# A change to a kernel

A Trainium2 kernel in raw Bass. Each change is traced through the code before it is run; then its result is given, and at the end why.

## The inputs

The reference program's inputs, by name, type and shape:

~~~text
x: float32 [2, 256, 512]
ctx_4096: float32 [2, 512, 512]
mask_BxSxS2_ff0: float32 [2, 256, 512]
g_xattn: float32 [4]
g_ffn: float32 [4]
L0_xattn_x1_scale: float32 [1]
L0_xattn_x1_zp: float32 [1]
L0_xattn_x2_scale: float32 [1]
L0_xattn_x2_zp: float32 [1]
L0_ffn_W_org: float32 [512, 512]
L0_ffn_lora_down: float32 [8, 512, 64]
L0_ffn_lora_up: float32 [8, 64, 512]
L0_ffn_lora_keys: float32 [8, 128]
L0_ffn_Wq: float32 [128, 512]
L1_xattn_Wq: float32 [512, 4096]
L1_xattn_Wk: float32 [512, 1024]
L1_xattn_Wv: float32 [512, 1024]
L1_xattn_Wo: float32 [4096, 512]
L1_xattn_q_norm_w: float32 [128]
L1_xattn_k_norm_w: float32 [128]
L1_ffn_c1_w: float32 [16, 512]
L1_ffn_c2_w: float32 [1792, 16]
L1_ffn_w1: float32 [1792, 512]
L1_ffn_w2t: float32 [1792, 512]
L2_xattn_wq: float32 [512, 4096]
L2_xattn_wk: float32 [512, 1024]
L2_xattn_wv: float32 [512, 1024]
L2_xattn_wo: float32 [4096, 512]
L2_ffn_W: float32 [512, 512]
L2_ffn_b: float32 [512]
L2_ffn_A: float32 [4, 8, 512]
L2_ffn_Bm: float32 [4, 512, 8]
L2_ffn_Wr: float32 [4, 512]
L3_xattn_Wq: float32 [1536, 512]
L3_xattn_Wk: float32 [384, 512]
L3_xattn_Wv: float32 [384, 512]
L3_xattn_Wo: float32 [512, 1536]
L3_ffn_gate_w: float32 [513, 3]
L3_ffn_gate_b: float32 [3]
L3_ffn_w1: float32 [3, 512, 512]
L3_ffn_b1: float32 [3, 512]
L3_ffn_w2: float32 [3, 512, 512]
L3_ffn_b2: float32 [3, 512]
~~~

## The kernel

This version passes the check below. Parts that the changes do not touch are left out, as marked.

~~~python
from contextlib import ExitStack
import numpy as np
import concourse.bass as bass
from concourse import mybir
F32 = mybir.dt.float32
BF16 = mybir.dt.bfloat16
ALU = mybir.AluOpType
ACT = mybir.ActivationFunctionType
AX = mybir.AxisListType
P = 128
D = 512
DC = D // P
# ... lines 13 to 32 left out
class Core:
    def __init__(self, nc, ctx):
# ... lines 35 to 40 left out
        self.xT = [self.sb(f"x_normed_T_{part}", [P, DC, TOK], BF16) for part in ("hi", "lo")]
        self.ctxT = [self.sb(f"context_T_{part}", [P, DC, NB * SC], BF16) for part in ("hi", "lo")]
# ... lines 43 to 187 left out
                ln.vector_norm(dve)
                dve.wait_ge(loaded_small, 32)
                link(dve.reciprocal(inv[:], qs[:, 0:4:2]))
                link(dve.tensor_scalar(cz[:], qs[:, 1:4:2], -1.0, 128.0, ALU.mult, ALU.add))
                link(dve.tensor_scalar(kcc[:], cz[:, 0:1], cz[:, 1:2], float(SC), ALU.mult, ALU.mult))
                dve.wait_ge(gates_done, 1)
                link(dve.tensor_scalar(gss[:], qs[:, 0:1], qs[:, 2:3], c.gates[:, 0:1], ALU.mult, ALU.mult))
                for t in range(NT):
                    ln.wait_normed(dve, t + 1)
                    link(dve.tensor_scalar(q1f[:], c.xn[:, t, :], inv[:, 0:1], qs[:, 1:2], ALU.mult, ALU.add))
                    link(dve.tensor_scalar(q1f[:], q1f[:], ROUND, -ROUND, ALU.add, ALU.add))
                    link(dve.tensor_scalar(q1f[:], q1f[:], 0.0, 255.0, ALU.max, ALU.min))
                    dve.tensor_scalar(q1[:, t, :], q1f[:], -128.0, 0.0, ALU.add, ALU.add,
                                      accum_out=rs[:, t:t + 1]).then_inc(q1_done, 1)
                    dve.wait_ge(q1_done, t + 1)
                    link(dve.tensor_scalar(rs2[:, t:t + 1], rs[:, t:t + 1], cz[:, 1:2], None, ALU.mult))
                dve.wait_ge(loaded_ctx, 16)
                for k in range(NB * KT):
                    v = q2f[:, k, :]
                    link(dve.tensor_scalar(v, ctx_nat[:, k, :], inv[:, 1:2], qs[:, 3:4], ALU.mult, ALU.add))
                    link(dve.tensor_scalar(v, v, ROUND, -ROUND, ALU.add, ALU.add))
                    link(dve.tensor_scalar(v, v, 0.0, 255.0, ALU.max, ALU.min))
                    dve.tensor_scalar(q2[:, k, :], v, -128.0, None, ALU.add).then_inc(q2_done, 1)
                for b in range(NB):
                    dve.wait_ge(colsum_done, b + 1)
                    dve.tensor_scalar(csb[:, b, :], c.bank(4 + b), cz[:, 0:1], kcc[:, 0:1],
                                      ALU.mult, ALU.add).then_inc(colsum_saved, 1)
                dve.wait_ge(colsum_saved, NB)
                for t in range(NT):
                    dve.wait_ge(prod_done, t + 1)
                    link(dve.scalar_tensor_tensor(tmp[:, t, :], c.bank(t), rs2[:, t:t + 1],
                                                  csb[:, t // 2, :], ALU.add, ALU.add))
                    dve.scalar_tensor_tensor(c.x[:, t, :], tmp[:, t, :], gss[:, 0:1], c.x[:, t, :],
                                             ALU.mult, ALU.add).then_inc(x_done, 1)
            @block.tensor
            def _(pe):
                pe.wait_ge(ident_steps, 6)
                for d in range(DC):
                    for t in range(NT):
                        if d == 0:
                            pe.wait_ge(q1_done, t + 1)
                        last = pe.matmul(c.bank(d, P, at=t * P), q1[:, t, d * P:(d + 1) * P], c.ident16[:],
                                         start=True, stop=True)
                    last.then_inc(q1_turned, 1)
                for b in range(NB):
                    for k in range(KT):
                        pe.wait_ge(q2_done, b * KT + k + 1)
                        last = pe.matmul(c.bank(4 + b), c.ones16[:], q2[:, b * KT + k, :],
                                         start=k == 0, stop=k == KT - 1)
                    last.then_inc(colsum_done, 1)
                pe.wait_ge(q1T_done, DC)
                for t in range(NT):
                    for k in range(KT):
                        last = pe.matmul(c.bank(t), q1T[:, k, t * P:(t + 1) * P], q2[:, (t // 2) * KT + k, :],
                                         start=k == 0, stop=k == KT - 1)
                    last.then_inc(prod_done, 1)
class Attention:
    UNITS = 16
    LAG = 2
    PV = LAG + 4
    WO = PV + 4
    LAST = WO + 15 - UNITS
    def __init__(self, core, tag, gate, heads, hd, latents, norm=False, rope=False, mask=False):
        self.c, self.tag, self.gate, self.G, self.HD = core, tag, gate, heads, hd
        self.norm, self.rope, self.mask = norm, rope, mask
        self.NK = SC + (SQ if latents else 0)
        self.KB = self.NK // P
        self.TILES = -(-self.NK // BANK)
        self.PER = self.KB // self.TILES
# ... lines 257 to 269 stand in the diff
        self.ln = LayerNorm(core)
        J, T, G = len(self.jobs), self.TILES, self.G
        self.rots = sum(1 for n in names if n[0] != "V") if rope else 0
        signals = {
            "qkv_loaded": 16 * G, "wo_loaded": 16 * G, "extra_loaded": 16 * (2 * norm + 4 * rope + mask),
            "qkv_hi": 3 * G, "qkv_lo": 3 * G, "wo_hi": 4 * G, "wo_lo": 4 * G,
            "job_made": 2 * G * J, "job_raw": 2 * G * self.total["raw"], "job_act": 2 * G * self.total["act"], "job_dve": 2 * G * self.total["dve"],
            "job_pool": 2 * G * self.total["pool"], "ms_done": 4 * G * norm, "pow_done": 2 * G * norm,
            "rot_summed": 2 * G * self.rots, "scored": 16 * G, "max_done": 16 * G, "bias_done": 16 * G,
            "exp_done": 16 * G, "recip_done": 16 * G, "prob_done": 16 * G, "turned": 16 * G * T,
            "pT_hi": 16 * G * T, "pT_lo": 16 * G * T, "pv_done": 4 * G, "o_hi": 4 * G, "o_lo": 4 * G,
            "wo_made": 8 * G, "x_done": 8 * G}
        self.before, found = {}, []
        for n, per_layer in signals.items():
            sem, before = core.attention_sems.get(n) or (core.sem(f"attn_{n}"), 0)
            self.before[sem.name] = before
            core.attention_sems[n] = (sem, before + per_layer)
            found.append(sem)
        (self.qkv_loaded, self.wo_loaded, self.extra_loaded, self.qkv_hi, self.qkv_lo, self.wo_hi, self.wo_lo,
         self.job_made, self.job_raw, self.job_act, self.job_dve, self.job_pool, self.ms_done, self.pow_done, self.rot_summed,
         self.scored, self.max_done, self.bias_done, self.exp_done, self.recip_done, self.prob_done, self.turned,
         self.pT_hi, self.pT_lo, self.pv_done, self.o_hi, self.o_lo, self.wo_made, self.x_done) = found
    def need(self, eng, sem, g, per, more):
        if isinstance(g, int):
            if per * g + more > 0:
                eng.wait_ge(sem, self.before[sem.name] + per * g + more)
        else:
            assert per + more > 0
            eng.wait_ge(sem, g * per + (more + self.before[sem.name]))
    def has(self, g, per, more):
        return not isinstance(g, int) or 0 <= per * g + more < per * self.G
    def score_cols(self, s):
        at = (s % 2) * 2 * BANK
        return at, at + self.NK
    def count(self, engine, j):
        return sum(self.by[engine][:j])
    def job_bank(self, j):
        return 3 if self.TILES == 1 and j % 2 else 7
    def through(self, engine, ahead, j):
        return 2 * self.total[engine], ahead * self.total[engine] + self.count(engine, j + 1)
    def back(self, kinds, ahead, j, n):
        while n:
            ahead, j = (ahead, j - 1) if j else (ahead - 1, len(self.jobs) - 1)
            n -= self.names[j][0] in kinds
        return ahead, j
    def raw(self, ahead, j):
        return self.job_sb[(ahead * self.total["raw"] + self.count("raw", j)) % 2]
    def slot_jobs(self, g, s, after):
        half = s // 8
        if isinstance(g, int) and (g >= self.G or (g == self.G - 1 and half == 1)):
            return []
        return [(j, n, half + 1) for j, (n, at, late) in enumerate(self.jobs) if at == s % 8 and late == after]
    def last_jobs(self, g, s):
        return self.slot_jobs(g, s - 1, 0) + self.slot_jobs(g, s - 1, 1) if s % 8 else []
    def job_cols(self, name):
        return {"K0": (0, SC), "K1": (SC, self.NK), "Q0": (0, 2), "Q1": (2, 4), "R0": (0, SC),
                "R1": (SC, self.NK), "V0": (0, SC // P), "V1": (SC // P, self.KB)}[name]
    def bank7_before(self, g, s, place, job=0):
        shift = 0
        while True:
            place -= 1
            if place < 0:
                s, place = s - 1, 2
            if s < 0:
                s, shift = s + self.UNITS, shift - 1
            at = g + shift if isinstance(g, int) else g
            if isinstance(g, int) and at < 0:
                j = len(self.jobs) - 1
                while self.job_bank(j) != self.job_bank(job):
                    j -= 1
                return "job", j, 0
            if place == 1:
                n = (s - self.WO) // 2
                if self.wo_bank == 7 and s % 2 == 0 and self.has(at, 8, n):
                    return "wo", 8 * shift + n
            else:
                jobs = self.slot_jobs(at, s, place // 2)
                if jobs and self.job_bank(jobs[-1][0]) == self.job_bank(job):
                    return "job", jobs[-1][0], jobs[-1][2] + 2 * shift
    def wait_bank7(self, pe, g, last):
        if last[0] == "wo":
            self.need(pe, self.x_done, g, 8, last[1] + 1)
            return
        j, ahead = last[1:]
        if self.names[j] == "N":
            self.need(pe, self.ms_done, g, 4, 2 * ahead + 1)
            return
        if not self.by["raw"][j]:
            self.need(pe, self.job_dve, g, *self.through("dve", ahead, j))
        else:
            self.need(pe, self.job_raw, g, *self.through("raw", ahead, j))
    def pe_job(self, pe, g, ahead, j, name, last7):
        c, b = self.c, ahead % 2
        HD = self.HD
# ... lines 364 to 370 stand in the diff
            self.need(pe, self.job_dve, g, 2 * self.total["dve"],
                      ahead * self.total["dve"] + self.count("dve", self.names.index("N") + 1))
        wk, wv, wq = ([w[:, :, i * HD:n * HD] for w in self.qkv] for i, n in ((0, 1), (1, 2), (2, 6)))
        if name[0] == "K":
            lo, hi = self.job_cols(name)
            src = c.ctxT if name == "K0" else c.xT
            base = b * SC if name == "K0" else b * SQ
            for d in range(DC):
                last = three(pe, c.bank(self.job_bank(j), hi - lo, HD), [w[:, d, :] for w in wk],
                             [x[:, d, base:base + hi - lo] for x in src], d == 0, d == DC - 1)
        elif name[0] == "Q":
            for i, h in enumerate(range(*self.job_cols(name))):
                for d in range(DC):
                    last = three(pe, c.bank(self.job_bank(j), SQ, HD, at=i * SQ), [w[:, d, h * HD:(h + 1) * HD] for w in wq],
                                 [x[:, d, b * SQ:(b + 1) * SQ] for x in c.xT], d == 0, d == DC - 1)
        elif name[0] == "V":
            for i, k in enumerate(range(*self.job_cols(name))):
                src = c.ctxT if name == "V0" else c.xT
                at = b * SC + k * P if name == "V0" else b * SQ + i * P
                for d in range(DC):
                    last = three(pe, c.bank(self.job_bank(j), HD, at=i * HD), [x[:, d, at:at + P] for x in src],
                                 [w[:, d, :] for w in wv], d == 0, d == DC - 1)
        elif name == "N":
            for sem, e in ((self.job_act, "act"), (self.job_pool, "pool")):
                self.need(pe, sem, g, 2 * self.total[e], ahead * self.total[e] + self.count(e, j))
            for i in range(self.KB + 8):
                sq, at = (self.k_sq, i) if i < self.KB else (self.q_sq, i - self.KB)
                for part in (1, 2):
                    last = pe.matmul(c.bank(self.job_bank(j), 1, at=i), sq[part][:, at * P:(at + 1) * P], c.ones16[:, 0:1],
                                     start=part == 1, stop=part == 2)
        else:
            lo, hi = self.job_cols(name)
            for i, k in enumerate(range(lo // P, hi // P)):
                for part in range(2):
                    last = pe.matmul(c.bank(self.job_bank(j), P, at=i * P), self.r_parts[part][:, k:k + 1].to_broadcast([P, P]),
                                     c.ident16[:], start=part == 0, stop=part == 1)
        last.then_inc(self.job_made, 1)
    def pe_turn(self, pe, g, s, i):
        c, U, u = self.c, self.UNITS, s - self.LAG
        if self.has(g, U, u):
            if i == 0:
                self.need(pe, self.prob_done, g, U, u + 1)
            m = u * self.TILES + i
            self.need(pe, self.pT_hi, g, U * self.TILES, m - 1)
            self.need(pe, self.pT_lo, g, U * self.TILES, m - 1)
            for k in range(self.PER):
                kb = i * self.PER + k
                last = pe.transpose(c.bank(4 + m % 2, P, at=k * P), self.E[u % 4][:, kb * P:(kb + 1) * P], c.ident[:])
            last.then_inc(self.turned, 1)
    def pe_slot(self, pe, g, s, live):
        c, U = self.c, self.UNITS
        HD = self.HD
        if live:
            b, t, h = s // 8, s % 8 // 4, s % 4
            if s % 8 == 0:
                for sem, e in ((self.job_act, "act"), (self.job_dve, "dve"), (self.job_pool, "pool")):
                    if e != "dve" or self.norm or self.rope:
                        self.need(pe, sem, g, 2 * self.total[e], b * self.total[e] + self.count(e, self.names.index("V0")))
            self.need(pe, self.max_done if self.mask else self.exp_done, g, U, s - 1)
            lo, hi = self.score_cols(s)
            q = [w[0:HD, h, t * P:(t + 1) * P] for w in self.qT[b]]
            cuts = [lo] + [m for m in (BANK, 3 * BANK) if lo < m < hi] + [hi]
            for u, v in zip(cuts, cuts[1:]):
                last = three(pe, c.ps[:, u:v], q, [w[0:HD, u - lo:v - lo] for w in self.kT[b]], True, True)
            last.then_inc(self.scored, 1)
        for j, name, ahead in self.slot_jobs(g, s, 0):
            self.pe_job(pe, g, ahead, j, name, self.bank7_before(g, s, 0, j))
        self.pe_turn(pe, g, s, 0)
        q, piece = (s - self.PV) // 4, (s - self.PV) % 4
        if self.has(g, 4, q):
            if piece == 0:
                for sem in (self.pT_hi, self.pT_lo):
                    self.need(pe, sem, g, U * self.TILES, 4 * (q + 1) * self.TILES)
                self.need(pe, self.o_hi, g, 4, q)
                self.need(pe, self.o_lo, g, 4, q)
                if q % 2 == 0:
                    for sem, e in ((self.job_act, "act"), (self.job_pool, "pool")):
                        self.need(pe, sem, g, 2 * self.total[e], (q // 2 + 1) * self.total[e])
            v, pT = self.v[q % 4 // 2], self.pT[q % 2]
            steps = [(k, x, y) for k in range(self.KB) for x, y in ((0, 0), (0, 1), (1, 0))]
            for i in range(piece * len(steps) // 4, (piece + 1) * len(steps) // 4):
                k, x, y = steps[i]
                last = pe.matmul(c.bank(6, BANK, HD), v[x][:, k, :], pT[y][:, k, :],
                                 start=i == 0, stop=i == len(steps) - 1)
            if piece == 3:
                last.then_inc(self.pv_done, 1)
        if self.TILES == 2:
            self.pe_turn(pe, g, s, 1)
        n = (s - self.WO) // 2
        if s % 2 == 0 and self.has(g, 8, n):
            if self.wo_bank == 7:
                self.wait_bank7(pe, g, self.bank7_before(g, s, 1))
            else:
                self.need(pe, self.x_done, g, 8, n)
            if n % 2 == 0:
                self.need(pe, self.o_hi, g, 4, n // 2 + 1)
                self.need(pe, self.o_lo, g, 4, n // 2 + 1)
            if n // 2 % 4 == 0:
                self.need(pe, self.wo_hi, g, 4, 4 * (n // 8) + 2 * (n % 2) + 2)
                self.need(pe, self.wo_lo, g, 4, 4 * (n // 8) + 2 * (n % 2) + 2)
            for h in (2 * (n % 2), 2 * (n % 2) + 1):
                last = three(pe, c.bank(self.wo_bank), [o[0:HD, h * P:(h + 1) * P] for o in self.oT[n // 2 % 2]],
                             [w[0:HD, h, :] for w in self.wo], h % 2 == 0, h % 2 == 1)
            last.then_inc(self.wo_made, 1)
        for j, name, ahead in self.slot_jobs(g, s, 1):
# ... lines 476 to 482 stand in the diff
    def act_split_qkv(self, act, g, more, part):
# ... lines 484 to 490 stand in the diff
    def derived(self, name):
        return name[0] == "R" or (self.rope and name[0] in "KQ")
    def act_raw(self, act, g, ahead, j, name):
        if not self.by["raw"][j]:
            return
        self.need(act, self.job_made, g, 2 * len(self.jobs), ahead * len(self.jobs) + j + 1)
        ahead2, j2 = self.back("V" if self.rope else "KQV", ahead, j, 2)
        for sem, e in ((self.job_dve, "dve"), (self.job_pool, "pool")):
            if self.by[e][j2]:
                self.need(act, sem, g, *self.through(e, ahead2, j2))
        lo, hi = self.job_cols(name)
        n, parts = {"K": (hi - lo, self.HD), "Q": (BANK, self.HD), "V": ((hi - lo) * self.HD, P)}[name[0]]
        act.activation(self.raw(ahead, j)[0:parts, 0:n], self.c.bank(self.job_bank(j), n, parts), ACT.Copy).then_inc(self.job_raw, 1)
    def act_job(self, act, g, ahead, j, name):
        c, b, HD = self.c, ahead % 2, self.HD
        if name == "N":
            return
        if name[0] == "R":
            lo, hi = self.job_cols(name)
            self.need(act, self.job_dve, g, 2 * self.total["dve"],
                 ahead * self.total["dve"] + self.count("dve", j + 1))
            last = act.activation(self.kT[b][0][:, lo:hi], self.k_raw[:, lo:hi], ACT.Copy)
        elif self.rope and name[0] != "V":
            rots = self.rots
            r = ahead * rots + sum(1 for n, *_ in self.jobs[:j] if n[0] != "V")
            self.need(act, self.rot_summed, g, 2 * rots, r + 1)
            last = act.activation(self.target(name, b, 0), self.rot[r % 2][:], ACT.Copy)
        else:
            raw = self.raw(ahead, j)
            self.need(act, self.job_raw, g, *self.through("raw", ahead, j))
            if name[0] == "K":
                lo, hi = self.job_cols(name)
                if self.norm:
                    act.activation(self.k_sq[0][:, lo:hi], raw[:, 0:hi - lo], ACT.Square)
                    last = act.activation(self.k_sq[1][:, lo:hi], raw[:, 0:hi - lo], ACT.Square)
                else:
                    last = act.activation(self.kT[b][0][0:HD, lo:hi], raw[0:HD, 0:hi - lo], ACT.Copy)
            elif name[0] == "Q":
                if self.norm:
                    lo, hi = self.job_cols(name)
                    act.activation(self.target(name, b, 0), raw[:], ACT.Copy, scale=self.qw[:, 0:1])
                    act.activation(self.q_sq[0][:, lo * SQ:hi * SQ], raw[:], ACT.Square)
                    last = act.activation(self.q_sq[1][:, lo * SQ:hi * SQ], raw[:], ACT.Square)
                else:
                    last = act.activation(self.target(name, b, 0), raw[0:HD, :], ACT.Copy)
            else:
                lo, hi = self.job_cols(name)
                last = act.activation(self.target(name, b, 0), raw[:, 0:(hi - lo) * HD], ACT.Copy)
        last.then_inc(self.job_act, 1)
    def target(self, name, b, part):
        lo, hi = self.job_cols(name)
        if name[0] == "K":
            return self.kT[b][part][0:self.HD, lo:hi]
        if name[0] == "Q":
            return self.qT[b][part][0:self.HD, lo:hi, :].rearrange("p h q -> p (h q)")
        return self.v[b][part][:, lo:hi, :].rearrange("p k d -> p (k d)")
    def act_turned(self, act, g, s, i):
        U, u = self.UNITS, s - self.LAG
        if self.has(g, U, u):
            q, h = u // 4, u % 4
            m = u * self.TILES + i
            self.need(act, self.turned, g, U * self.TILES, m + 1)
            if h == 0 and i == 0:
                self.need(act, self.pv_done, g, 4, q - 1)
            act.activation(self.pT[q % 2][0][:, i * self.PER:(i + 1) * self.PER, h * P:(h + 1) * P],
                           self.c.bank(4 + m % 2, self.PER * P).rearrange("p (k q) -> p k q", q=P),
                           ACT.Copy).then_inc(self.pT_hi, 1)
    def act_slot(self, act, g, s, live):
        c, U, HD = self.c, self.UNITS, self.HD
        if live:
            b, t, h = s // 8, s % 8 // 4, s % 4
            self.need(act, self.bias_done, g, U, s + 1)
            lo, hi = self.score_cols(s)
            E = self.E[s % 4]
            if self.norm:
                scale = self.q_scale[b][:, h * 2 + t:h * 2 + t + 1]
            else:
                scale = 1.0 if self.mask else float(HD) ** -0.5
            act.activation(E[:], E[:] if self.mask else c.ps[:, lo:hi], ACT.Exp, bias=self.bias[:, s:s + 1],
                           scale=scale, accum_out=self.sums[:, s:s + 1]).then_inc(self.exp_done, 1)
# ... lines 571 to 577 stand in the diff
            h = s - 7
            if h == 0:
                self.need(act, self.wo_loaded, g, 16, 16)
            if h % 2 == 0:
                self.need(act, self.wo_made, g, 8, h // 2 - 1)
            act.activation(self.wo[0][0:HD, h, :], self.wo_raw[0:HD, h, :], ACT.Copy).then_inc(self.wo_hi, 1)
        q = (s - self.WO + 1) // 4
        if (s - self.WO + 1) % 4 == 0 and self.has(g, 4, q):
            self.need(act, self.pv_done, g, 4, q + 1)
            self.need(act, self.wo_made, g, 8, 2 * (q - 1))
            act.activation(self.oT[q % 2][0][0:HD, :], c.bank(6, BANK, HD), ACT.Copy).then_inc(self.o_hi, 1)
        if self.TILES == 2:
# ... lines 590 to 595 stand in the diff
        for part in self.split_parts(g, s):
            self.act_split_qkv(act, g, 1, part)
    def dve_job(self, dve, g, ahead, j, name, part=None):
        c, b, HD = self.c, ahead % 2, self.HD
        if not self.by["dve"][j]:
            return
        made = (2 * len(self.jobs), ahead * len(self.jobs) + j + 1)
        act_counts = (2 * self.total["act"], ahead * self.total["act"] + self.count("act", j + 1))
        if name == "N":
            if part == 0:
                self.need(dve, self.job_made, g, *made)
                dve.tensor_scalar(self.ms[:], c.bank(7, self.KB + 8), 1.0 / HD, 1e-6, ALU.mult, ALU.add)\
                   .then_inc(self.ms_done, 1)
                return
            self.need(dve, self.pow_done, g, 2, ahead + 1)
            dve.tensor_copy(self.r_parts[0][:], self.r[:, 0:self.KB]).then_inc(self.ms_done, 1)
            dve.tensor_scalar(self.q_scale[b][:], self.r[:, self.KB:], float(HD) ** -0.5, None, ALU.mult)
            dve.tensor_scalar(self.q_scale_neg[b][:], self.r[:, self.KB:], -float(HD) ** -0.5, None, ALU.mult)
            self.need(dve, self.ms_done, g, 4, 2 * ahead + 2)
            last = dve.tensor_tensor(self.r_parts[1][:], self.r[:, 0:self.KB], self.r_parts[0][:], ALU.subtract)
        elif name[0] == "R":
            lo, hi = self.job_cols(name)
            self.need(dve, self.job_made, g, *made)
            last = dve.tensor_tensor(self.k_raw[:, lo:hi], self.k_raw[:, lo:hi], c.bank(7, hi - lo), ALU.mult)
        elif self.rope:
            r = ahead * self.rots + self.count("dve", j)
            H = HD // 2
            cos, sin = (self.k_cos, self.k_sin) if name[0] == "K" else (self.q_cos, self.q_sin)
            self.need(dve, self.job_made, g, *made)
            self.need(dve, self.job_pool, g, *self.through("pool", *self.back("KQ", ahead, j, 2)))
            made = c.bank(self.job_bank(j))
            dve.tensor_tensor(self.rot[r % 2][:], made, cos[:], ALU.mult)
            dve.tensor_tensor(self.rot2[r % 2][0:H, :], made[H:HD, :], sin[H:HD, :], ALU.mult)
            last = dve.tensor_tensor(self.rot2[r % 2][H:HD, :], made[0:H, :], sin[0:H, :], ALU.mult)
        elif name[0] == "K":
            lo, hi = self.job_cols(name)
            self.need(dve, self.job_raw, g, *self.through("raw", ahead, j))
            self.need(dve, self.job_pool, g, *self.through("pool", ahead - 1, self.names.index("R1")))
            last = dve.tensor_scalar(self.k_raw[:, lo:hi], self.raw(ahead, j)[:, 0:hi - lo], self.kw[:, 0:1], None,
                                     ALU.mult)
        else:
            self.need(dve, self.job_act, g, *act_counts)
            last = dve.scalar_tensor_tensor(self.target(name, b, 1), self.raw(ahead, j)[:], self.qw[:, 0:1],
                                            self.target(name, b, 0), ALU.mult, ALU.subtract)
        last.then_inc(self.job_dve, 1)
    def dve_turned(self, dve, g, s, i):
        U, u = self.UNITS, s - self.LAG
        if self.has(g, U, u):
            q, h = u // 4, u % 4
            m = u * self.TILES + i
            self.need(dve, self.pT_hi, g, U * self.TILES, m + 1)
            blocks = slice(i * self.PER, (i + 1) * self.PER)
            dve.tensor_tensor(self.pT[q % 2][1][:, blocks, h * P:(h + 1) * P],
                              self.c.bank(4 + m % 2, self.PER * P).rearrange("p (k q) -> p k q", q=P),
                              self.pT[q % 2][0][:, blocks, h * P:(h + 1) * P],
                              ALU.subtract).then_inc(self.pT_lo, 1)
    def dve_slot(self, dve, g, s, live):
        c, U, HD = self.c, self.UNITS, self.HD
        if live:
            b, t, h = s // 8, s % 8 // 4, s % 4
            lo, hi = self.score_cols(s)
            self.need(dve, self.scored, g, U, s + 1)
            top = self.top[:, s:s + 1]
            if self.mask:
                dve.memset(self.bias[:, s:s + 1], 0.0)
                dve.tensor_tensor_reduce(out=self.E[s % 4][:], in0=c.ps[:, lo:hi], in1=self.mask_sb[:, 2 * b + t, :],
                                         scale=1.0, scalar=-3.0e38, op0=ALU.add, op1=ALU.max,
                                         accum_out=top).then_inc(self.max_done, 1)
            else:
                dve.reduce_max(top, c.ps[:, lo:hi], AX.X).then_inc(self.max_done, 1)
            self.need(dve, self.max_done, g, U, s + 1)
            by = self.q_scale_neg[b][:, h * 2 + t:h * 2 + t + 1] if self.norm else \
                (-1.0 if self.mask else -float(HD) ** -0.5)
            dve.tensor_scalar(self.bias[:, s:s + 1], top, by, None, ALU.mult).then_inc(self.bias_done, 1)
        if self.has(g, U, s - 1):
            u = (s - 1) % U
            self.need(dve, self.exp_done, g, U, s)
            dve.reciprocal(self.recip[:, u:u + 1], self.sums[:, u:u + 1]).then_inc(self.recip_done, 1)
            self.need(dve, self.recip_done, g, U, s)
            dve.tensor_scalar(self.E[u % 4][:], self.E[u % 4][:], self.recip[:, u:u + 1], None, ALU.mult)\
               .then_inc(self.prob_done, 1)
        for j, name, ahead in self.last_jobs(g, s):
            if self.norm and name[0] in "KQ":
                self.dve_job(dve, g, ahead, j, name, 0)
        for j, name, ahead in self.slot_jobs(g, s, 0):
            if self.rope and name[0] in "KQ":
                self.dve_job(dve, g, ahead, j, name, 0)
        self.dve_turned(dve, g, s, 0)
        for j, name, ahead in self.slot_jobs(g, s, 0):
            if name[0] == "R":
                self.dve_job(dve, g, ahead, j, name, 0)
        q = (s - self.WO + 1) // 4
        if (s - self.WO + 1) % 4 == 0 and self.has(g, 4, q):
            self.need(dve, self.o_hi, g, 4, q + 1)
            dve.tensor_tensor(self.oT[q % 2][1][0:HD, :], c.bank(6, BANK, HD), self.oT[q % 2][0][0:HD, :],
                              ALU.subtract).then_inc(self.o_lo, 1)
        if self.TILES == 2:
            self.dve_turned(dve, g, s, 1)
        n = (s - self.WO) // 2
        if s % 2 == 0 and self.has(g, 8, n):
            t = n // 2 % 4
            self.need(dve, self.wo_made, g, 8, n + 1)
            dve.scalar_tensor_tensor(c.x[:, t, :], c.bank(self.wo_bank), c.gates[:, self.gate:self.gate + 1],
                                     c.x[:, t, :], ALU.mult, ALU.add).then_inc(self.x_done, 1)
        for j, name, ahead in self.last_jobs(g, s):
            if name == "N":
                self.dve_job(dve, g, ahead, j, name, 1)
        for j, name, ahead in self.slot_jobs(g, s, 1):
            if name == "N" or name[0] == "R":
                self.dve_job(dve, g, ahead, j, name, 0)
    def pool_split_qkv(self, pool, g, more, part):
        cols = self.piece_cols(part)
        self.need(pool, self.qkv_hi, g, 3, 3 * more + part + 1)
        pool.tensor_tensor(self.qkv[1][:, :, cols], self.qkv_raw[:, :, cols], self.qkv[0][:, :, cols],
                           ALU.subtract).then_inc(self.qkv_lo, 1)
    def pool_job(self, pool, g, ahead, j, name):
        b, HD = ahead % 2, self.HD
        if name == "N":
            self.need(pool, self.ms_done, g, 4, 2 * ahead + 1)
            pool.tensor_tensor(self.r[:], self.ms[:], self.c.minus_half[:, 0:self.KB + 8], ALU.pow)\
                .then_inc(self.pow_done, 1)
            return
        dst = None
        if name[0] == "R":
            src = self.k_raw[:, slice(*self.job_cols(name))]
            name = "K" + name[1]
        elif self.norm and name[0] in "KQ":
            lo, hi = self.job_cols(name)
            sq, cols = (self.k_sq, slice(lo, hi)) if name[0] == "K" else (self.q_sq, slice(lo * SQ, hi * SQ))
            dst, src = (sq[2][:, cols], sq[1][:, cols]), sq[0][:, cols]
        elif self.rope and name[0] in "KQ":
            r = ahead * self.rots + self.count("dve", j)
            self.need(pool, self.job_dve, g, *self.through("dve", ahead, j))
            src = self.rot[r % 2][:]
            pool.tensor_tensor(src, src, self.rot2[r % 2][:], ALU.add).then_inc(self.rot_summed, 1)
        else:
            lo, hi = self.job_cols(name)
            n, parts = {"K": (hi - lo, HD), "Q": (BANK, HD), "V": ((hi - lo) * HD, P)}[name[0]]
            src = self.raw(ahead, j)[0:parts, 0:n]
        self.need(pool, self.job_act, g, *self.through("act", ahead, j))
        low, high = dst or (self.target(name, b, 1), self.target(name, b, 0))
        pool.tensor_tensor(low, src, high, ALU.subtract).then_inc(self.job_pool, 1)
    def pool_slot(self, pool, g, s, live):
        for j, name, ahead in self.slot_jobs(g, s, 0):
            self.pool_job(pool, g, ahead, j, name)
        if live and 7 <= s < 7 + GROUP:
            h = s - 7
            self.need(pool, self.wo_hi, g, 4, h + 1)
            pool.tensor_tensor(self.wo[1][0:self.HD, h, :], self.wo_raw[0:self.HD, h, :],
                               self.wo[0][0:self.HD, h, :], ALU.subtract).then_inc(self.wo_lo, 1)
        for j, name, ahead in self.slot_jobs(g, s, 1):
            self.pool_job(pool, g, ahead, j, name)
        for part in self.split_parts(g, s):
            self.pool_split_qkv(pool, g, 1, part)
    def rounds(self, eng, slot):
        for s in range(self.UNITS):
            slot(eng, 0, s, True)
        with eng.Fori(1, self.G - 1) as g:
            for s in range(self.UNITS):
                slot(eng, g, s, True)
        for s in range(self.UNITS):
# ... lines 757 to 759 left out
    def run(self, w_qkv, w_o, extra):
        c, HD, ln = self.c, self.HD, self.ln
        with ExitStack() as st:
            sb = lambda name, shape, dt=F32: c.sb(f"{self.tag}_{name}", shape, dt, st)
            pair = lambda name, shape: [sb(f"{name}_{p}", shape, BF16) for p in ("hi", "lo")]
            self.qkv_raw, self.qkv = sb("qkv_raw", [P, DC, self.W]), pair("qkv", [P, DC, self.W])
# ... lines 766 to 776 left out
            if self.norm:
# ... lines 778 to 785 left out
            if self.rope:
# ... lines 787 to 793 left out
            WQKV, WO = DC * self.W, GROUP * D
            with c.nc.Block() as block:
                @block.sync
                def _(sp):
# ... lines 798 to 803 left out
                    load_qkv(slice(0, WQKV), 0)
# ... lines 805 to 807 left out
                    load_qkv(slice(WQKV, 2 * WQKV), 1)
                    load_wo(slice(0, WO))
# ... lines 810 to 815 left out
                    load_wo(slice((self.G - 1) * WO, self.G * WO))
                @block.gpsimd
                def _(pool):
                    ln.gpsimd(pool)
                    for part in range(3):
                        self.pool_split_qkv(pool, 0, 0, part)
                    for j, (name, *_) in enumerate(self.jobs):
# ... lines 823 to 825 left out
                def _(act):
                    for part in range(3):
                        self.act_split_qkv(act, 0, 0, part)
# ... lines 829 to 831 left out
                    for j, (name, *_) in enumerate(self.jobs):
                        self.act_raw(act, 0, 0, j, name)
                        self.act_job(act, 0, 0, j, name)
                    self.rounds(act, self.act_slot)
                @block.vector
                def _(dve):
# ... lines 838 to 841 left out
                    for j, (name, *_) in enumerate(self.jobs):
                        self.dve_job(dve, 0, 0, j, name, 0)
                        if name == "N":
# ... lines 845 to 847 left out
                def _(pe):
                    ln.tensor_turn(pe)
                    ln.wait_parts(pe)
                    for j, (name, *_) in enumerate(self.jobs):
# ... lines 852 to 876 left out
def lora_experts(nc, core, a):
    c, E, R, K = core, 8, 64, 128
# ... lines 879 to 885 left out
    with ExitStack() as st:
        w = Pieces(c, "l0f", st)
        _, down = w.add("down", [P, DC, E * R])
        _, worg = w.add("worg", [P, DC, D])
        _, up = w.add("up", [P, E * R // P, D])
        sb = lambda name, shape, dt=F32: c.sb(f"l0f_{name}", shape, dt, st)
        wq, keys = sb("wq", [P, DC, K]), sb("keys", [K, E])
        xm, q_all, coef = sb("x_mean", [P, DC, NB]), sb("q_all", [K, NB, P]), sb("coef", [P, NB, E])
        top, bias, sums, rec = (sb(n, [P, NB]) for n in ("top", "bias", "sums", "recip"))
        rowc = sb("row_coef", [P, NB, E * R // P])
        hf = sb("h_float", [P, E * R // P, TOK])
        hT = [sb(f"h_{p}", [P, E * R // P, TOK], BF16) for p in ("hi", "lo")]
        M = E * R // P
        with nc.Block() as block:
# ... lines 900 to 915 left out
            def _(act):
# ... lines 917 to 920 left out
                for b in range(NB):
                    act.wait_ge(bias_done, 1)
                    act.activation(coef[:, b, :], c.bank(5, E, at=b * E), ACT.Exp, bias=bias[:, b:b + 1],
                                   scale=float(K) ** -0.5, accum_out=sums[:, b:b + 1]).then_inc(exp_done, 1)
# ... lines 925 to 928 left out
            def _(dve):
# ... lines 930 to 936 left out
                for b in range(NB):
                    dve.tensor_scalar(q_all[:, b, :], c.bank(4, 1, at=b).to_broadcast([K, P]), 1.0 / SQ, None,
# ... lines 939 to 941 left out
                dve.tensor_scalar(bias[:], top[:], -float(K) ** -0.5, None, ALU.mult).then_inc(bias_done, 1)
# ... lines 943 to 945 left out
                dve.tensor_copy(rowc[0:R], coef[0:R, :, 0:E:2]).then_inc(coef_done, 1)
                dve.tensor_copy(rowc[R:P], coef[R:P, :, 1:E:2]).then_inc(coef_done, 1)
# ... lines 948 to 1128 left out
def gated_lora(nc, core, a):
    c, E, R = core, 4, 8
    G = E * R + E
# ... lines 1132 to 1136 left out
    with ExitStack() as st:
# ... lines 1138 to 1149 left out
        with nc.Block() as block:
            @block.sync
            def _(sp):
# ... lines 1153 to 1155 left out
                sp.dma_start(bm_raw[0:E * R, :], a["l2_bm"]).then_inc(w.items[2][3], 16)
# ... lines 1157 to 1175 left out
            def _(dve):
# ... lines 1177 to 1181 left out
                link(dve.reduce_max(top[:], ga[:, :, E * R:], AX.X))
                dve.tensor_tensor(e[:], ga[:, :, E * R:], each(top, E), ALU.subtract).then_inc(sub_done, 1)
# ... lines 1184 to 1189 left out
                for t in range(NT):
                    dve.tensor_tensor(gp[:, t, 0:E * R].rearrange("p (e r) -> p e r", e=E),
                                      ga[:, t, 0:E * R].rearrange("p (e r) -> p e r", e=E),
                                      e[:, t, :].unsqueeze(2).to_broadcast([P, E, R]), ALU.mult).then_inc(gp_done, 1)
# ... lines 1194 to 1226 left out
def routed_experts(nc, core, a):
# ... lines 1228 to 1236 left out
    with ExitStack() as st:
# ... lines 1238 to 1243 left out
        order = [0, 2, 1, 4, 3, 5]
# ... lines 1245 to 1258 left out
        with nc.Block() as block:
            @block.sync
            def _(sp):
# ... lines 1262 to 1265 left out
                for i in order:
                    w.load(sp, i, a["l3_w1" if i % 2 == 0 else "l3_w2"][:, i // 2])
            @block.gpsimd
            def _(pool):
# ... lines 1270 to 1273 left out
                for n, i in enumerate([6] + order):
# ... lines 1275 to 1283 left out
            def _(act):
                w.scalar_hi(act, 6)
                ln.scalar_hi(act)
                for d in range(DC):
                    ln.wait_lo(act, d + 1)
                    for b in range(NB):
                        for k, (lo, hi) in enumerate(((0, VIS), (VIS, SQ))):
# ... lines 1291 to 1294 left out
                for i in order[:1]:
# ... lines 1296 to 1298 left out
                for i in order[1:]:
# ... lines 1300 to 1313 left out
            def _(dve):
# ... lines 1315 to 1358 left out
                for b in range(NB):
                    rows = slice(2 * b, 2 * b + 2)
# ... lines 1361 to 1373 left out
            def _(pe):
# ... lines 1375 to 1377 left out
                def up(e):
                    ready(2 + order.index(2 * e))
# ... lines 1380 to 1387 left out
                def down(e):
                    ready(2 + order.index(2 * e + 1))
# ... lines 1390 to 1426 left out
def build(nc, a, out):
    with ExitStack() as ctx:
# ... lines 1429 to 1431 left out
        Attention(core, "l1x", 2, 8, 128, True, norm=True).run(
            a["l1_qkv"], a["l1_wo"], {"qw": a["l1_qw"], "kw": a["l1_kw"]})
        sparse_rows(nc, core, a)
        Attention(core, "l2x", 4, 8, 128, False, rope=True, mask=True).run(
# ... lines 1436 to 1505 left out
~~~

## The check

Each version is built for the chip and then run in the instruction-level simulator with its race detector on. The run must end, and the outputs must be finite and agree with the reference within bounds. A version can fail by a data race, a semaphore race, a deadlock, NaN or inf, wrong values, a read of memory that it has not written, or a refusal by the build. The simulator fills memory that was never written with NaN and refuses most reads of bytes that still belong to an earlier tile.

## Change 1, to the kernel above

~~~diff
--- before.py
+++ after.py
@@ -257,13 +257,14 @@
         self.wo_bank = 7 if self.TILES == 2 else 1
         self.W = (2 + GROUP) * hd
         if norm:
-            self.jobs = [("K0", 0, 0), ("Q0", 1, 0), ("K1", 2, 0), ("Q1", 3, 0), ("N", 4, 1), ("R0", 6, 0),
+            self.jobs = [("Q0", 0, 0), ("Q1", 1, 0), ("K0", 2, 0), ("K1", 3, 0), ("N", 4, 0), ("R0", 6, 0),
                          ("R1", 6, 1), ("V0", 7, 0), ("V1", 7, 1)]
         elif rope:
             self.jobs = [("K0", 0, 0), ("Q0", 2, 0), ("Q1", 4, 0), ("V0", 6, 0)]
         else:
             self.jobs = [("K0", 0, 0), ("Q0", 1, 0), ("K1", 2, 0), ("Q1", 3, 0), ("V0", 6, 0), ("V1", 7, 0)]
         names = self.names = [j[0] for j in self.jobs]
+        self.order = "QKV" if norm else "KQV"
         self.by = {"raw": [n[0] == "V" or (n[0] in "KQ" and not rope) for n in names], "act": [n != "N" for n in names],
                    "dve": [(norm or rope) and n[0] != "V" for n in names], "pool": [n != "N" for n in names]}
         self.total = {e: sum(v) for e, v in self.by.items()}
@@ -364,7 +365,7 @@
         if last7:
             self.wait_bank7(pe, g, last7)
         if name[0] in "KVQ":
-            part = 3 * (ahead // 2) + 1 + "KQV".index(name[0])
+            part = 3 * (ahead // 2) + 1 + self.order.index(name[0])
             self.need(pe, self.qkv_hi, g, 3, part)
             self.need(pe, self.qkv_lo, g, 3, part)
         if name[0] == "R":
@@ -476,7 +477,7 @@
             self.pe_job(pe, g, ahead, j, name, self.bank7_before(g, s, 2, j))
     def piece_cols(self, part):
         HD = self.HD
-        return (slice(0, HD), slice(2 * HD, self.W), slice(HD, 2 * HD))[part]
+        return {"K": slice(0, HD), "Q": slice(2 * HD, self.W), "V": slice(HD, 2 * HD)}[self.order[part]]
     def split_parts(self, g, s):
         last = isinstance(g, int) and g >= self.G - 1
         return [] if last else {3: [0], 5: [1], 7: [2]}.get(s, [])
@@ -484,7 +485,7 @@
         if part == 0:
             self.need(act, self.qkv_loaded, g, 16, 16 * (more + 1))
         if more:
-            j = max(i for i, n in enumerate(self.names) if n[0] == "KQV"[part])
+            j = max(i for i, n in enumerate(self.names) if n[0] == self.order[part])
             self.need(act, self.job_made, g, 2 * len(self.jobs), len(self.jobs) + j + 1)
         cols = self.piece_cols(part)
         act.activation(self.qkv[0][:, :, cols], self.qkv_raw[:, :, cols], ACT.Copy).then_inc(self.qkv_hi, 1)
@@ -571,7 +572,7 @@
         for j, name, ahead in self.slot_jobs(g, s, 0):
             self.act_raw(act, g, ahead, j, name)
         for j, name, ahead in self.last_jobs(g, s):
-            if self.derived(name):
+            if self.norm and self.derived(name):
                 self.act_job(act, g, ahead, j, name)
         self.act_turned(act, g, s, 0)
         if live and 7 <= s < 7 + GROUP:
@@ -590,6 +591,9 @@
             self.act_turned(act, g, s, 1)
         for j, name, ahead in self.slot_jobs(g, s, 1):
             self.act_raw(act, g, ahead, j, name)
+        for j, name, ahead in self.last_jobs(g, s):
+            if self.rope and self.derived(name):
+                self.act_job(act, g, ahead, j, name)
         for j, name, ahead in self.slot_jobs(g, s, 0) + self.slot_jobs(g, s, 1):
             if not self.derived(name):
                 self.act_job(act, g, ahead, j, name)
~~~

### Trace

1. The diff in order.
- Job table (norm only): order becomes Q0, Q1, K0, K1, N, R0, R1, V0, V1. N goes from `("N", 4, 1)` to `("N", 4, 0)`. Raw slots and PSUM bank 7 order follow.
- `self.order`: "QKV" for norm, "KQV" otherwise.
- `pe_job`: the part number waited on in `qkv_hi` and `qkv_lo` comes from `self.order`.
- `piece_cols`: the column slice of `qkv` for each part, by letter.
- `act_split_qkv`: the job whose `job_made` is awaited before `qkv[0]` is overwritten.
- `act_slot`: derived jobs of the last slot stay early for norm. For rope they move after the second turn and `act_raw`.

2. Split pieces under norm. Part 0 is Q, `slice(2 * HD, self.W)`, part 1 K, part 2 V. The PE asks for part `3 * (ahead // 2) + 1 + index`: Q0 of ahead 0 needs 1, K0 needs 2, V0 needs 3. For ahead 2 they are 4, 5, 6. ACT and Pool split in part order and both take columns from `piece_cols`, so counts and columns agree.

3. Could a split overwrite weights still in use? `split_parts` gives slots 3, 5, 7. Part 0 at slot 3 waits `job_made` for Q1 of ahead 1, issued at slot 1. Part 1 at slot 5 waits for K1, issued at slot 3. Part 2 at slot 7 waits for V1, issued late in slot 7, and the ACT split stands at the end of its slot. Pool waits `qkv_hi`. All are covered by `len(self.jobs) + j + 1`.

4. Raw buffers. Raw counts are Q0:0, Q1:1, K0:2, K1:3, V0:4, V1:5, modulo 2. `act_raw` for K0 calls `back("KQV", ..., 2)`, which lands on Q0, and waits its DVE and Pool counts. DVE does Q0 in slot 1 through `last_jobs`, before K0 at slot 2. V0 lands on K0. The reuse is ordered.

5. Squares and the K product. Could Q0 of ahead 1 overwrite `q_sq[1]` while the N matmuls of ahead 0 read it? `act_raw` first waits `job_made` for Q0 of ahead 1. That increment sits on a matmul issued after those of N, and the Trainium skill's TensorE page says matmuls start and complete in program order. DVE's write of `k_raw` waits on Pool through R1 of `ahead - 1`. Both close.

6. Where is each job type called in `dve_slot`, now that N has `late` 0? `slot_jobs(g, s, after)` keeps only entries with `at == s % 8 and late == after`. The calls are:
- `last_jobs`: `if self.norm and name[0] in "KQ"`, part 0.
- `slot_jobs(g, s, 0)`: `if self.rope and name[0] in "KQ"`.
- `slot_jobs(g, s, 0)`: `if name[0] == "R"`.
- `last_jobs`: `if name == "N"`, part 1.
- `slot_jobs(g, s, 1)`: `if name == "N" or name[0] == "R"`, part 0.
N at slot 4 now appears in `slot_jobs(g, 4, 0)`, where neither filter accepts it. The only loop calling part 0 for N asks for `after` 1 and at slot 4 gets an empty list. `dve_slot` is printed in full and the diff does not touch it.

7. What does part 0 supply? It waits `job_made`, writes `self.ms` from bank 7 and does `.then_inc(self.ms_done, 1)`. Part 1 does the other increment, on `r_parts[0]`. The signal table holds `"ms_done": 4 * G * norm`: two per N, two Ns per round.

8. Counts by hand, relative to `before`. The prologue runs `dve_job(dve, 0, 0, j, name, 0)` over every job. The body of its N case is left out, but part 1 there fits the two-per-N total, so `ms_done` is 2 and `pow_done` 1 after it.
Round g = 0, slot 4: `slot_jobs(0, 4, 0)` gives N with ahead 1. PE runs the N matmuls and raises `job_made`. Pool runs `pool_job` for N and waits `4 * 0 + 2 * 1 + 1 = 3` on `ms_done`. DVE finishes slot 4 without adding anything to `ms_done`, so it stays at 2 and Pool stops.
Slot 5: DVE reaches `last_jobs(0, 5)`, which holds N, and calls part 1. That waits `pow_done` at `ahead + 1 = 2`. Only Pool's pow instruction raises `pow_done`, and Pool stands before it. DVE stops.

9. Can another increment bring `ms_done` to 3? It is raised only in the N branch of `dve_job`: the part 0 line, which is skipped, and the `r_parts[0]` copy, which stands behind the blocked `pow_done` wait. The later rounds stand behind the same blocked queue. The cycle is Pool waiting on DVE and DVE waiting on Pool.

10. The PE joins it. For R0 at slot 6, `bank7_before(0, 6, 0, ...)` goes back through slot 5 and place 1 of slot 4, where `n = (4 - 10) // 2 = -3` fails `has`. It returns N, and `wait_bank7` then wants `ms_done` at 3. The R wait on `job_dve` through N fails too.

11. The remaining rope hunk. ACT now makes the derived job of slot s at the end of slot s + 1. `rot_summed` comes from Pool in its slot s before Pool's own `job_act` wait. The `job_act` order stays K0 (slot 1), Q0 (3), Q1 (5), V0 (6). No cycle appears from this move, and this layer runs after l1x in any case.

12. Weighing. The splits, raw reuse and part numbers hold together. The move of N to place 0 removes its first DVE part from every round, and this is met on every schedule in round 0 of the l1x layer, with no race found ahead of it. The forecast is a deadlock between Pool's `ms_done` wait and DVE's `pow_done` wait, with PE stopping behind them.

Verdict before the run: it deadlocks (chance of passing: 3 in 100).

### Result

The version deadlocked.

~~~text
DeadlockException: Deadlock detected!
simulate(): machine quiescent with 35 timeline(s) still parked — deadlock:
  core 0 I-1021: parked on SemWait { wait: SyncWait { sync_type: semaphore, id: 161, ant_name: Some("attn_bias_done"), wait_mode: sem_ge_imm, wait_value: Some(7), wait_reg: None }, receive_overhead_ns: 8 }
  core 0 I-15131: parked on SemWait { wait: SyncWait { sync_type: semaphore, id: 148, ant_name: Some("attn_qkv_lo"), wait_mode: sem_ge_reg, wait_value: None, wait_reg: Some("SP_tmp_663") }, receive_overhead_ns: 0 }
  core 0 I-1875: parked on SemWait { wait: SyncWait { sync_type: semaphore, id: 157, ant_name: Some("attn_pow_done"), wait_mode: sem_ge_imm, wait_value: Some(2), wait_reg: None }, receive_overhead_ns: 7 }
[cut]
~~~

## Trying a fix

Step 8 found it: `attn_pow_done` at 2 is DVE's part 1 wait in slot 5, and `attn_bias_done` at 7 is ACT in slot 6. The message is cut before Pool's wait. DVE must run N's part 0 before its `wo_made` wait, since `bank7_before` puts N ahead of slot 4's output product.

~~~diff
--- before.py
+++ after.py
@@ -687,5 +687,5 @@
         self.dve_turned(dve, g, s, 0)
         for j, name, ahead in self.slot_jobs(g, s, 0):
-            if name[0] == "R":
+            if name == "N" or name[0] == "R":
                 self.dve_job(dve, g, ahead, j, name, 0)
         q = (s - self.WO + 1) // 4
~~~

Part 0 now raises `ms_done` to 3 in slot 4, so Pool's power and DVE's part 1 can follow, and each N again gives two increments. PE issues N before its first turn, and DVE reads bank 7 before waiting for `wo_made`, so no new cycle appears. N needs K1 from ACT and Pool, both due in slot 3. The remaining risk is a race hidden by the early stop in the reordered raw buffers, squares or split weights, or in the rope move; the counts checked show none. Chance of passing: 88 in 100.

The patched version passed the check.

The pass confirms that N's part 0 in slot 4 breaks the cycle between Pool and DVE; the patched version was not run on a chip. It is a cure: no wait is dropped, and the new job order, the split order and the rope move stay. The check ran them together, so no hunk is proven alone. The printed loops show no second place to mend.

## Why change 1 failed

The rule comes from the code: a wait needs an increment that its engine can still reach. Before the change, `late` 1 let the last loop of `dve_slot` pick N up, so the same filters were complete for the old table. A chip would hang as well (not run): the Trainium skill's page on debugging hangs names unsatisfiable semaphore waits as a cause.

The trace in hindsight. The forecast was right, and by the true cause. Step 6 decided it by running each filter of `dve_slot` against N's new place; steps 8 and 9 gave the counts, and these hold. Pool's 3 on `ms_done` recounts correctly but is not among the printed lines.

Step 8 rested on the left-out prologue body for N, and said so; the printed wait for 2 agrees with its reading. Step 10's PE wait also recounts correctly and is not confirmed by a printed line. The doubts closed in steps 2 to 5 and 11 agree with the pass of the patched version, which keeps those lines.

To carry over. When a job in a schedule table changes its place within a slot, check for each engine with a part in that job that some loop's filter still accepts it at the new place, for every part of it, and that no increment of it stands behind a wait that can pass only after that increment.
